# A change to a kernel

A Trainium2 kernel in raw Bass. Each change is traced through the code before it is run; then its result is given, and at the end why.

## The inputs

The reference program's inputs, by name, type and shape:

~~~text
x: float32 [1, 1024, 128]
ctx_768: float32 [1, 6404, 96]
L0_xattn_q_w: float32 [128, 128]
L0_xattn_q_b: float32 [128]
L0_xattn_k_w: float32 [96, 128]
L0_xattn_k_b: float32 [128]
L0_xattn_v_w: float32 [96, 128]
L0_xattn_v_b: float32 [128]
L0_xattn_ln_g: float32 [128]
L0_xattn_ln_b: float32 [128]
L0_xattn_tln_g: float32 [96]
L0_xattn_tln_b: float32 [96]
L0_ffn_norm_w: float32 [128]
L0_ffn_w1: float32 [512, 128]
L0_ffn_w3: float32 [512, 128]
L0_ffn_w2: float32 [128, 512]
L0_ffn_gate_w: float32 [8, 128]
L0_ffn_a1: float32 [8, 16, 128]
L0_ffn_b1: float32 [8, 512, 16]
L0_ffn_a3: float32 [8, 16, 128]
L0_ffn_b3: float32 [8, 512, 16]
L0_ffn_a2: float32 [8, 16, 512]
L0_ffn_b2: float32 [8, 128, 16]
~~~

## The kernel

This version passes the check below. Parts that the changes do not touch are left out, as marked.

~~~python
import numpy as np
import concourse.bass as bass
from concourse import mybir
from contextlib import ExitStack
def xattn_ffn(nc, x, ctx_in, q_w, q_b, k_w, k_b, v_w, v_b, ln_g, ln_b, tln_g, tln_b,
              norm_w, w1, w3, w2, gate_w, a1, b1, a3, b3, a2, b2, out):
    fp32 = mybir.dt.float32
    bf16 = mybir.dt.bfloat16
    ALU = mybir.AluOpType
    ACT = mybir.ActivationFunctionType
    AX = mybir.AxisListType
    T, D = x.shape[1], x.shape[2]
    NK, L = ctx_in.shape[1], ctx_in.shape[2]
    H = 16
    DH = D // H
    TA = T // 128
    NT = NK // 128
    NM = NT * 128
    NL = NK - NM
    HALF = T // 2
    F = w1.shape[0]
    FC = F // 128
    E, R = a1.shape[0], a1.shape[1]
    LN_EPS, RMS_EPS, LORA = 1e-5, 1e-6, 2.0
    QSCALE = float(1.0 / np.sqrt(np.float32(DH)))
    QROW = 32
    KR = QROW + 9 * DH
    VW = 32
    YW = DH + 1
    CT = 8
    CW = CT * 128
    NC = -(-NT // CT)
    MB = 512
    GT = MB // 128
    NB = -(-NM // MB)
    MAXB = NB * TA
    AHEAD = 2 * TA
    ROWS_AT = NT - 6
    PR = 5
    PAIRS = NT // 2
    LAG = 3
    MLAG = 3
    EARLY = 4
    TE = EARLY * GT
    KNR = 4
    WSTEPS = 6 + E
    TERMS = [(i, j) for i in range(3) for j in range(3)][:128 // R]
    DOWN_LAG = FC + 2
    HR = 3
    def mx_bank(b):
        return b % 2 if b < 4 else (b - 2) % 3
    LEFT_AT = 2
    def chunk(c):
        return c * CW, min(CW, NM - c * CW)
    def group(g):
        return g * MB, min(MB, NM - g * MB)
    q_parts = nc.dram_tensor("q_parts", (H, 9 * DH, T), bf16, kind="Internal").ap()
    y_parts = nc.dram_tensor("y_parts", (2, H, YW, T), fp32, kind="Internal").ap()
    la_parts = nc.dram_tensor("la_parts", (2, 3, E * R, T), bf16, kind="Internal").ap()
    lb_parts = nc.dram_tensor("lb_parts", (2, 3, E * R, F), bf16, kind="Internal").ap()
    k_parts = nc.dram_tensor("k_parts", (H, 3 * DH, NM), bf16, kind="Internal").ap()
    ctx = ExitStack()
    with ctx:
        def sb(name, shape, dt=fp32):
            return ctx.enter_context(nc.sbuf_tensor(name, shape, dt))
        def pb(name, shape, dt=fp32):
            return ctx.enter_context(nc.psum_tensor(name, shape, dt))
        def sem(name):
            return ctx.enter_context(nc.semaphore(name))
# ... lines 70 to 75 left out
        probs = sb("probs", [128, PR, T])
        blockmax = sb("blockmax", [128, TA, NB + 1])
        negmax = sb("negmax", [128, TA])
        mparts = sb("mparts", [128, TA, 2], bf16)
# ... lines 80 to 88 left out
        ctx_sb = space1[:, 0:NT * L].rearrange("p (j l) -> p j l", l=L)
        kn_t = space1[0:L + 1, NT * L:NT * L + KNR * MB]
        kn_t = kn_t.rearrange("p (g n) -> p g n", g=KNR)
        q_t = space1[:, NT * L + KNR * MB:NT * L + KNR * MB + T]
        lb = space1[:, 0:E * F].bitcast(bf16).rearrange("p (m e f) -> p m e f", m=2, e=E)
        b_split = space1[:, E * F:E * F + 3 * F].bitcast(bf16).rearrange("p (j n) -> p j n", j=3)
# ... lines 95 to 101 left out
        base = [w.rearrange("p (c m t) -> p c m t", c=FC, m=2)
                for w in (space1[:, E * F:2 * E * F], space2[:, 3 * T:3 * T + E * F])]
        k_split = [space2[:, 1536 * i:1536 * (i + 1)].bitcast(bf16).rearrange("p (s n) -> p s n", s=3)
                   for i in range(2)]
        q_split = space2[:, 3072:4608].bitcast(bf16).rearrange("p (s n) -> p s n", s=3)
        split_r = space2[:, 4608:5632].rearrange("p (i n) -> p i n", i=2)
        z_sb = space2[:, 5632:6656].rearrange("p (a d) -> p a d", d=D)
        xn_t = space2[:, 6656:7680]
# ... lines 110 to 128 left out
        QB, LNG, LNB, TLG, TLB, NW = range(6)
# ... lines 130 to 144 left out
        op0_w, op1_w = k_op[0][:, :].bitcast(fp32), k_op[1][:, :].bitcast(fp32)
        left_p = op0_w[:, 0:TA * H * NL].rearrange("p (a n) -> p a n", a=TA)
        left_pt = op0_w[0:H * NL, 512:512 + T]
        tmp = op0_w[:, 1536:1536 + T].rearrange("p (a d) -> p a d", a=TA)
        zt = op1_w[:, 0:T].rearrange("p (a d) -> p a d", a=TA)
        la_res = [op1_w[:, T:2 * T], op1_w[:, 0:T]]
        uv_t = op0_w[:, 0:HR * T].rearrange("p (i m t) -> p i m t", i=HR, m=2)
        v_flat = v_all[:, :, :].rearrange("p j d -> p (j d)")
        la = [w.bitcast(bf16).rearrange("p (m t) -> p m t", m=2)
              for w in [v_flat[:, e * T:(e + 1) * T] for e in range(E - 2)] +
              [v_head[i][:, :, :].rearrange("p j w -> p (j w)")[:, 0:T] for i in range(2)]]
        gt = op1_w[:, T + 2 * HALF:T + 2 * HALF + 8 * TA * E].rearrange("p (i a e) -> p i a e", i=8, a=TA)
        gs = sb("gs", [128, 8, TA])
        rden = sb("rden", [128, TA, H])
        first = sb("first", [128, E])
        SC = pb("SC", [128, 2, T])
        MX = pb("MX", [128, 3, MB])
        AC = pb("AC", [128, HALF])
        SCB = SC[:, :, :].rearrange("p a (b c) -> p (a b) c", c=MB)
        names = ("const_ready masks_ready pool_step x_in w_in qw_in cols_in ctx_in_s ctxl_in ffn_in "
                 "rows_ready masks0_ready bn_done sd_done xt_ready xn_ready q_ps q_ready q_hi q_mid q_res q_lo "
                 "cvar_done csd_done cstat_ready cn_ready cn_act_ready ct_ps kn_ready k_ps k_hi k_res k_mid k_lo "
                 "v_ps v_ready k_stored q_stored lt_ps lt_ready lk_ps lk_ready lv_ps lv_ready lrep_ready "
                 "ls_ps ls_ready prep_ps prep_ready prep_sum masked_ready "
                 "lz_ready lp_ready lpt_ps lpt_ready y_ps y_sum var1_done sd1_done zt_ready sq_done ms_done sd2_done "
                 "tn_ready tt_ps tt_ready lg_ps lg_sub lg_exp gates_ready h_ps silu_ready act_ready "
                 "bt_split b_stored b_loaded la_ps la_hi la_mid la_res_done la_ready la_stored base_ps base_ready uv_ready "
                 "down_ps down_used out_ready out_stored").split()
        S = {n: sem(n) for n in names}
        k_loaded = [[sem(f"k_loaded{i}_{c}") for c in range(NC)] for i in range(2)]
        y_stored = [sem(f"y_stored{i}") for i in range(2)]
        kg_loaded = [sem(f"kg_loaded{i}") for i in range(2)]
        y_loaded = sem("y_loaded")
        la_loaded = [sem(f"la_loaded{e}") for e in range(E)]
        q_loaded = sem("q_loaded")
        qm_loaded = sem("qm_loaded")
        st_done = sem("st_done")
        exp_done = sem("exp_done")
        pv_done = sem("pv_done")
        acc_free = sem("acc_free")
        mb_done = sem("mb_done")
        mx_done = sem("mx_done")
        m_ready = sem("m_ready")
# ... lines 188 to 194 left out
        PVC = 3
        def y_tile(a, c0, c1):
            return MX[:, a // 3, (a % 3) * H * YW + c0:(a % 3) * H * YW + c1]
        block = ctx.enter_context(nc.Block())
        @block.sync
        def _(sp):
# ... lines 201 to 221 left out
            sp.dma_start(gate_nat[:, :], gate_w).then_inc(S["ffn_in"], 16)
            for i, part in enumerate(("q_hi", "q_mid", "q_lo")):
                sp.wait_ge(S[part], 1)
                for j in range(3):
                    r0 = (3 * i + j) * DH
                    sp.dma_start(q_parts[:, r0:r0 + DH, :], q_split[:, i, :]).then_inc(S["q_stored"], 16)
            def load_q(dst, h, done):
                sp.dma_start(dst[QROW:KR, :], q_parts[h, :, :] if isinstance(h, int) else
                             q_parts[bass.ds(h, 1), :, :].rearrange("a r t -> (a r) t")).then_inc(done, 16)
            def load_k(par, h, c):
                n0, w = chunk(c)
                src = (k_parts[h, :, n0:n0 + w] if isinstance(h, int) else
                       k_parts[bass.ds(h, 1), :, n0:n0 + w].rearrange("a r n -> (a r) n"))
                for i in range(3):
                    r0 = QROW + 3 * DH * i
                    sp.dma_start(k_op[par][r0:r0 + 3 * DH, n0:n0 + w], src).then_inc(k_loaded[par][c], 16)
            def store_k(gi):
                n0, w = group(gi)
                c, o = gi // 2, (gi % 2) * MB
                sp.wait_ge(S["k_lo"], gi + 1)
                sp.wait_ge(S["k_mid"], gi + 1)
                sp.wait_ge(S["k_hi"], gi + 1)
                for j in range(3):
                    sp.dma_start(k_parts[:, j * DH:(j + 1) * DH, n0:n0 + w],
                                 k_split[c % 2][:, j, o:o + w]).then_inc(S["k_stored"], 16)
            store_k(0)
            sp.wait_ge(S["q_stored"], 9 * 16)
            load_q(q_max[0], 0, qm_loaded)
            load_q(q_exp[0], 0, q_loaded)
            for gi in range(NB):
                n0, w = group(gi)
                if gi >= 1:
                    store_k(gi)
# ... lines 255 to 257 left out
                for i in range(3):
                    r0 = QROW + 3 * DH * i
                    sp.dma_start(k_op[0][r0:r0 + 3 * DH, n0:n0 + w],
                                 k_parts[0, :, n0:n0 + w]).then_inc(kg_loaded[gi % 2], 16)
                if gi == 2:
                    sp.wait_ge(qm_loaded, 16)
# ... lines 264 to 266 left out
            def head_loads(h, par, more):
                sp.wait_ge(st_done, h * NT + 1)
                load_q(q_exp[1 - par], h + 1, q_loaded)
                if more:
                    load_q(q_max[par], h + 2, qm_loaded)
                    for c in range(NC):
                        sp.wait_ge(st_done, h * NT + min(CT * (c + 1), NT))
                        load_k(par, h + 2, c)
            def store_sums(h, par):
                sp.wait_ge(acc_free, h + 2)
                for q in range(4):
                    dst = (y_parts[q // 2, h] if isinstance(h, int) else
                           y_parts[q // 2, bass.ds(h, 1)].rearrange("a r t -> (a r) t"))
                    sp.dma_start(dst[:, (q % 2) * HALF:(q % 2 + 1) * HALF],
                                 sums[par][32 * q:32 * q + YW, :]).then_inc(y_stored[par], 16)
# ... lines 282 to 317 left out
        def _(pool):
            g = nc.gpsimd
            n = 0
            def step(ins):
                nonlocal n
                n += 1
                ins.then_inc(S["pool_step"], 1)
                pool.wait_ge(S["pool_step"], n)
            def block_mask(m, w):
                step(g.memset(m[:, :], 1.0))
                step(g.affine_select(out=m[:, :], in_=m[:, :], compare_op=ALU.is_ge, fill=0.0, base=0,
                                     pattern=[[-w, m.shape[1]]], channel_multiplier=1))
                step(g.affine_select(out=m[:, :], in_=m[:, :], compare_op=ALU.is_ge, fill=0.0, base=w - 1,
                                     pattern=[[w, m.shape[1]]], channel_multiplier=-1))
# ... lines 332 to 336 left out
            step(g.tensor_copy(ident_b[:, :], ident[:, :]))
            pool.sem_inc(S["const_ready"], 1)
            for i in range(2):
                g.memset(q_max[i][0:QROW, :], 0.0)
                g.memset(q_exp[i][0:QROW, :], 0.0)
                step(g.memset(k_op[i][0:QROW, :], 1.0))
                pool.sem_inc(S["rows_ready"], 1)
                if i == 0:
                    block_mask(head_mask, DH)
                    block_mask(left_mask, NL)
                    pool.sem_inc(S["masks0_ready"], 1)
            for e in range(E):
                g.memset(first[:, e:e + 1], float(E - e))
            block_mask(expert_mask, R)
            pool.sem_inc(S["masks_ready"], 1)
            for i in range(2):
                step(g.tensor_tensor(sum_sel[:, i, :], ident[:, 32 * i:32 * i + YW],
                                     ident[:, 64 + 32 * i:64 + 32 * i + YW], ALU.add))
            for i in range(2):
                pool.sem_inc(y_stored[i], 64)
            pool.wait_ge(S["q_mid"], 1)
            g.tensor_tensor(q_split[:, 2, :], split_r[:, :, :].rearrange("p i n -> p (i n)"),
                            q_split[:, 1, :], ALU.subtract).then_inc(S["q_lo"], 1)
            def v_copy(par, h):
                g.tensor_copy(v_head[par][:, :, 0:DH], v_all[:, :, bass.ds(h * DH, DH)]).then_inc(vh_ready, 1)
            def left_max_copy(h):
                g.tensor_copy(blockmax[:, :, NB:NB + 1], left_max[:, :, bass.ds(h, 1)]).then_inc(lm_ready, 1)
            def mparts_copy(h):
                g.tensor_copy(mparts_all[:, bass.ds(h, 1), :, :].rearrange("p h a s -> p (h a s)"),
                              mparts[:, :, :].rearrange("p a s -> p (a s)")).then_inc(ms_ready, 1)
            for st in range(1, WSTEPS + 2 + LAG):
                gi = st - 1
                if gi < NB:
                    n0, w = group(gi)
                    c, o = gi // 2, (gi % 2) * MB
                    pool.wait_ge(S["k_mid"], gi + 1)
                    g.tensor_tensor(k_split[c % 2][:, 2, o:o + w], split_r[:, gi % 2, 0:w],
                                    k_split[c % 2][:, 1, o:o + w], ALU.subtract).then_inc(S["k_lo"], 1)
                if st == 1:
                    pool.wait_ge(S["lt_ready"], 1)
                    g.tensor_copy(knl_rep[:, :, :],
                                  knl_t[:, :].unsqueeze(1).to_broadcast([L + 1, H, NL])).then_inc(S["lrep_ready"], 1)
                if st in (4, 5):
                    step(g.memset(v_head[st - 4][:, :, :], 0.0))
                    step(g.memset(v_head[st - 4][:, :, DH:DH + 1], 1.0))
                if st == 6:
                    pool.wait_ge(S["ls_ready"], 1)
                    left_max_copy(0)
                e = st - (6 + LAG - 1)
                if 0 <= e < E:
                    if e == 0:
                        pool.wait_ge(S["prep_ready"], 6)
                    if e >= 2:
                        pool.wait_ge(S["prep_ps"], 6 + e - 1)
                    g.tensor_scalar(masked[:, e % 2, :], b2_t[:, :], expert_mask[:, e:e + 1], None,
                                    ALU.mult).then_inc(S["masked_ready"], 1)
                e = st - (6 + LAG + 1)
                if 0 <= e < E:
                    pool.wait_ge(S["prep_ready"], 6 + e + 1)
                    g.tensor_tensor(w2e[:, e, :], w2e[:, e, :], w_t[:, 2, :], ALU.add).then_inc(S["prep_sum"], 1)
            pool.wait_ge(S["v_ready"], NB)
            v_copy(0, 0)
            def after_max(h, more):
                pool.wait_ge(m_ready, h + 1)
                mparts_copy(h)
                if more:
                    left_max_copy(h + 1)
            def head(h, par, more):
                pool.wait_ge(pv_done, h * PAIRS + PVC)
                v_copy(1 - par, h + 1)
                after_max(h + 1, more)
            after_max(0, True)
            pool.wait_ge(S["prep_ready"], WSTEPS)
            bt = b_t[:, :, :].rearrange("p m f -> p (m f)")
            step(g.tensor_copy(b_split[:, 0, :], bt))
            step(g.tensor_tensor(b_res, bt, b_split[:, 0, :], ALU.subtract))
            step(g.tensor_copy(b_split[:, 1, :], b_res))
            g.tensor_tensor(b_split[:, 2, :], b_res, b_split[:, 1, :], ALU.subtract).then_inc(S["bt_split"], 1)
            with pool.Fori(0, H // 2 - 1) as i:
                head(i * 2, 0, True)
                head(i * 2 + 1, 1, True)
            head(H - 2, 0, False)
            for n_h in range(2 * E * FC):
                u, c = n_h // FC, n_h % FC
                pool.wait_ge(S["silu_ready"], n_h + 1)
                if c == 0 and u >= 2:
                    pool.wait_ge(S["down_ps"], u - 1)
                g.tensor_tensor(act_t[:, u % 2, c, :], uv_t[:, n_h % HR, 0, :], uv_t[:, n_h % HR, 1, :],
                                ALU.mult).then_inc(S["act_ready"], 1)
        @block.scalar
        def _(act):
            s = nc.scalar
            vectors = ((q_b, D), (ln_g, D), (ln_b, D), (tln_g, L), (tln_b, L), (norm_w, D))
            def load_vector(i):
                v, w = vectors[i]
                act.dma_start(cols[0:w, i:i + 1], v.rearrange("(p a) -> p a", a=1)).then_inc(S["cols_in"], 16)
# ... lines 433 to 444 left out
            s.activation(xn_t, SC[:, 0, :], ACT.Identity, bias=cols[:, LNB:LNB + 1],
                         scale=cols[:, LNG:LNG + 1]).then_inc(S["xn_ready"], 1)
            act.wait_ge(S["cvar_done"], 1)
            s.activation(statl[:, 2:3], statl[:, 1:2], ACT.Sqrt)
            s.activation(stat[:, 2, 0:TE], stat[:, 1, 0:TE], ACT.Sqrt).then_inc(S["csd_done"], 1)
            def kn_evac(gi):
                n0, w = group(gi)
                act.wait_ge(S["ct_ps"], gi + 1)
                if gi >= KNR:
                    act.wait_ge(S["v_ps"], gi - KNR + 1)
                s.activation(kn_t[0:L, gi % KNR, 0:w], SCB[0:L, 0, 0:w], ACT.Identity,
                             bias=cols[0:L, TLB:TLB + 1], scale=cols[0:L, TLG:TLG + 1]).then_inc(S["kn_ready"], 1)
            kn_evac(0)
            act.wait_ge(S["q_ready"], 1)
            s.activation(q_split[:, 0, :], q_t, ACT.Copy).then_inc(S["q_hi"], 1)
            act.wait_ge(S["lt_ps"], 1)
            s.activation(knl_t[0:L, :], AC[0:L, 0:NL], ACT.Identity, bias=cols[0:L, TLB:TLB + 1],
                         scale=cols[0:L, TLG:TLG + 1]).then_inc(S["lt_ready"], 1)
            act.wait_ge(S["q_res"], 1)
            s.activation(q_split[:, 1, :], split_r[:, :, :].rearrange("p i n -> p (i n)"), ACT.Copy).then_inc(S["q_mid"], 1)
            def ctx_norm(gi):
                for j in range(gi * GT, min(gi * GT + GT, NT)):
                    ins = s.activation(ctx_sb[:, j, :], ctx_sb[:, j, :], ACT.Identity,
                                       bias=stat[:, 1, j:j + 1], scale=stat[:, 3, j:j + 1])
                ins.then_inc(S["cn_act_ready"], 1)
            def k_first(gi):
                n0, w = group(gi)
                c, o = gi // 2, (gi % 2) * MB
                act.wait_ge(S["k_ps"], gi + 1)
                if gi >= 4:
                    act.wait_ge(S["k_stored"], 48 * (gi - 3))
                s.activation(k_split[c % 2][:, 0, o:o + w], SCB[:, 2 + gi % 2, 0:w], ACT.Copy).then_inc(S["k_hi"], 1)
            def k_second(gi):
                n0, w = group(gi)
                c, o = gi // 2, (gi % 2) * MB
                act.wait_ge(S["k_res"], gi + 1)
                s.activation(k_split[c % 2][:, 1, o:o + w], split_r[:, gi % 2, 0:w], ACT.Copy).then_inc(S["k_mid"], 1)
            def v_evac(gi):
                n0, w = group(gi)
                act.wait_ge(S["v_ps"], gi + 1)
                s.activation(v_all[:, gi * GT:gi * GT + w // 128, :].rearrange("p j d -> p (j d)"),
                             AC[:, 0:w], ACT.Copy).then_inc(S["v_ready"], 1)
            def prep_evac(k):
                act.wait_ge(S["prep_ps"], k + 1)
                bank = SCB[:, 1, :]
                if k < 3:
                    ins = s.activation(w_t[:, k, :], bank, ACT.Copy)
                elif k < 5:
                    ins = s.activation(b_t[:, k - 3, :], bank, ACT.Copy, scale=LORA)
                elif k == 5:
                    s.activation(b2_t[:, :], bank[:, 0:D], ACT.Copy)
                    s.activation(a_t[:, :, :].rearrange("p m n -> p (m n)"), bank[:, 128:128 + 2 * E * R], ACT.Copy)
                    ins = s.activation(gate_t[:, :], bank[:, 384:384 + E], ACT.Copy)
                else:
                    ins = s.activation(w2e[:, k - 6, :], bank, ACT.Copy, scale=LORA)
                ins.then_inc(S["prep_ready"], 1)
            for st in range(1, WSTEPS + LAG + 1):
                if st < NB:
                    kn_evac(st)
                if st <= NB:
                    k_first(st - 1)
                if st == 2:
                    act.wait_ge(S["cvar_done"], 2)
                    s.activation(stat[:, 2, TE:NT], stat[:, 1, TE:NT], ACT.Sqrt).then_inc(S["csd_done"], 1)
                if EARLY <= st + 1 < NB:
                    if st + 1 == EARLY:
                        act.wait_ge(S["cstat_ready"], 2)
                    ctx_norm(st + 1)
                if 0 <= st - LAG - 1 < NB:
                    v_evac(st - LAG - 1)
                if st <= NB:
                    k_second(st - 1)
                if 0 <= st - LAG - 1 < WSTEPS:
                    prep_evac(st - LAG - 1)
            def m_rows(par, h):
                act.wait_ge(mt_done, h + 1)
                s.activation(q_exp[par][0:2, :], MX[0:2, 2, :].bitcast(bf16), ACT.Copy).then_inc(mrow_ready, 1)
            act.sem_inc(exp_done, 2)
            act.sem_inc(acc_free, 1)
            m_rows(0, 0)
            def head(h, par, next_max):
                for j in range(NT):
# ... lines 527 to 529 left out
                    if not next_max and j == LEFT_AT + 4:
                        act.wait_ge(S["lpt_ps"], 1)
                        s.activation(left_pt, MX[0:H * NL, 0:2, :].rearrange("p a b -> p (a b)"),
                                     ACT.Copy).then_inc(S["lpt_ready"], 1)
                    if j == ROWS_AT and next_max:
                        m_rows(1 - par, h + 1)
# ... lines 536 to 539 left out
                act.wait_ge(y_stored[par], 32 * (h - par) + 64)
                s.activation(sums[par][:, :], AC[:, :], ACT.Copy).then_inc(acc_free, 1)
            with act.Fori(0, H // 2 - 1) as i:
                head(i * 2, 0, True)
# ... lines 544 to 554 left out
            for hf in range(2):
                act.wait_ge(S["tt_ps"], hf + 1)
                s.activation(t_t[:, hf * HALF:(hf + 1) * HALF], SCB[:, hf, :], ACT.Copy,
                             scale=cols[:, NW:NW + 1]).then_inc(S["tt_ready"], 1)
            for m in range(2):
                act.wait_ge(S["la_ps"], m + 1)
                s.activation(la_split[m][:, 0, :], SC[:, 1 - m, :], ACT.Copy).then_inc(S["la_hi"], 1)
            for m in range(2):
                act.wait_ge(S["la_res_done"], m + 1)
                s.activation(la_split[m][:, 1, :], la_res[m], ACT.Copy).then_inc(S["la_mid"], 1)
            act.wait_ge(S["lg_sub"], 1)
            s.activation(gt[:, 1, :, :], gt[:, 0, :, :], ACT.Exp).then_inc(S["lg_exp"], 1)
            for n_b in range(4 * FC):
                hf, c, m = n_b // (2 * FC), n_b // 2 % FC, n_b % 2
                act.wait_ge(S["base_ps"], n_b + 1)
                s.activation(base[hf][:, c, m, :], SCB[:, n_b % 4, :], ACT.Copy).then_inc(S["base_ready"], 1)
            for n_h in range(2 * E * FC):
                act.wait_ge(S["uv_ready"], n_h + 1)
                s.activation(uv_t[:, n_h % HR, 0, :], uv_t[:, n_h % HR, 0, :], ACT.Silu).then_inc(S["silu_ready"], 1)
        @block.vector
        def _(dve):
            v = nc.vector
            n = 0
            def link(ins):
                nonlocal n
                n += 1
                ins.then_inc(dve_link, 1)
                dve.wait_ge(dve_link, n)
            def stats(src, eps):
                for a in range(TA):
                    v.bn_stats(bnx[:, a, :], src[:, a, :])
                link(v.memset(statl[:, 3:4], 0.0))
                for a in range(TA):
                    v.bn_aggr(mvx[:, a, :], bnx[:, a, :])
                link(v.memset(statl[:, 3:4], 0.0))
                v.tensor_scalar(mvx[:, :, 1], mvx[:, :, 1], eps, None, ALU.add).then_inc(S["bn_done"], 1)
            def normalise(dst, src, i):
                link(v.reciprocal(rx[:, i, :], rx[:, i, :]))
                for a in range(TA):
                    ins = v.tensor_scalar(dst[:, a, :], src[:, a, :], mvx[:, a, 0:1], rx[:, i, a:a + 1],
                                          ALU.subtract, ALU.mult)
                link(ins)
            dve.wait_ge(S["x_in"], 16)
# ... lines 598 to 604 left out
            def ctx_stats(j0, j1):
                mean, var, t = stat[:, 0, j0:j1], stat[:, 1, j0:j1], stat[:, 3, j0:j1]
                link(v.tensor_tensor(mean, bn[:, j0:j1, 1], bn[:, j0:j1, 4], ALU.add))
                link(v.tensor_tensor(var, bn[:, j0:j1, 1], bn[:, j0:j1, 4], ALU.subtract))
                link(v.tensor_tensor(var, var, var, ALU.mult))
                link(v.tensor_tensor(t, bn[:, j0:j1, 2], bn[:, j0:j1, 5], ALU.add))
                link(v.tensor_scalar(t, t, 1.0 / L, LN_EPS, ALU.mult, ALU.add))
                link(v.tensor_scalar(mean, mean, 0.5, None, ALU.mult))
                v.scalar_tensor_tensor(var, var, 0.25, t, ALU.mult, ALU.add).then_inc(S["cvar_done"], 1)
            def ctx_norm(gi):
                for j in range(gi * GT, gi * GT + GT):
                    ins = v.tensor_scalar(ctx_sb[:, j, :], ctx_sb[:, j, :], stat[:, 0, j:j + 1],
                                          stat[:, 3, j:j + 1], ALU.subtract, ALU.mult)
                ins.then_inc(S["cn_ready"], 1)
            def bn_tiles(j0, j1):
                for j in range(j0, j1):
                    ins = v.bn_stats(bn[:, j, :], ctx_sb[:, j, :])
                return ins
# ... lines 623 to 627 left out
            link(v.tensor_scalar(statl[:, 1:2], statl[:, 1:2], LN_EPS, None, ALU.add))
            ctx_stats(0, TE)
            dve.wait_ge(S["csd_done"], 1)
            link(v.reciprocal(stat[:, 3, 0:TE], stat[:, 2, 0:TE]))
            link(v.reciprocal(statl[:, 3:4], statl[:, 2:3]))
            link(v.tensor_scalar(ctx_left[:, :], ctx_left[:, :], statl[:, 0:1], statl[:, 3:4],
                                 ALU.subtract, ALU.mult))
            dve.sem_inc(S["cstat_ready"], 1)
            ctx_norm(0)
            ctx_norm(1)
            dve.wait_ge(S["q_ps"], 1)
            link(v.tensor_scalar(q_t, SC[:, 1, :], cols[:, QB:QB + 1], QSCALE, ALU.add, ALU.mult))
            dve.sem_inc(S["q_ready"], 1)
            ctx_norm(2)
            dve.wait_ge(S["q_hi"], 1)
            v.tensor_tensor(split_r[:, :, :].rearrange("p i n -> p (i n)"), q_t, q_split[:, 0, :],
                            ALU.subtract).then_inc(S["q_res"], 1)
            ctx_norm(3)
            dve.wait_ge(S["ctx_in_s"], 2 * 16)
            TM = (TE + NT) // 2
            link(bn_tiles(TE, TM))
            def k_residual(gi):
                n0, w = group(gi)
                c, o = gi // 2, (gi % 2) * MB
                dve.wait_ge(S["k_hi"], gi + 1)
                if gi >= 2:
                    dve.wait_ge(S["k_lo"], gi - 1)
                else:
                    dve.wait_ge(S["q_lo"], 1)
                v.tensor_tensor(split_r[:, gi % 2, 0:w], SCB[:, 2 + gi % 2, 0:w],
                                k_split[c % 2][:, 0, o:o + w], ALU.subtract).then_inc(S["k_res"], 1)
            def left_keys(st):
                if st == 1:
                    dve.wait_ge(S["lk_ps"], 1)
                    dve.wait_ge(S["masks0_ready"], 1)
                    link(v.tensor_copy(kl_t[:, :], AC[:, 8:8 + NL]))
                    v.tensor_tensor(kl_bd[:, :, :], kl_t[:, :].unsqueeze(1).to_broadcast([128, H, NL]),
                                    head_mask[:, :].unsqueeze(2).to_broadcast([128, H, NL]),
                                    ALU.mult).then_inc(S["lk_ready"], 1)
                elif st == 2:
                    dve.wait_ge(S["lv_ps"], 1)
                    v.tensor_tensor(v_left[:, 0:D].rearrange("p (h d) -> p h d", h=H),
                                    AC[0:H * NL, 128:256].rearrange("p (h d) -> p h d", h=H),
                                    left_mask[:, :].unsqueeze(2).to_broadcast([H * NL, H, DH]), ALU.mult)
                    v.tensor_copy(v_left[:, D:D + H], left_mask[:, :]).then_inc(S["lv_ready"], 1)
                elif st == 3:
                    dve.wait_ge(S["ls_ps"], 1)
                    link(v.tensor_copy(left_scores[:, :, :].rearrange("p a n -> p (a n)"), AC[:, :]))
                    v.tensor_reduce(left_max[:, :, :], left_scores[:, :, :].rearrange("p a (h n) -> p a h n", n=NL),
                                    axis=AX.X, op=ALU.max).then_inc(S["ls_ready"], 1)
            def max_block(h, b):
                kb, a = b // TA, b % TA
                w = min(MB, NM - kb * MB)
                dve.wait_ge(mb_done, h * MAXB + b + 1)
                v.tensor_reduce(blockmax[:, a, kb:kb + 1], MX[:, mx_bank(b), 0:w], axis=AX.X,
                                op=ALU.max).then_inc(mx_done, 1)
            def max_final(h):
                dve.wait_ge(mx_done, (h + 1) * MAXB)
                dve.wait_ge(lm_ready, h + 1)
                dve.wait_ge(ms_ready, h + 1)
                v.tensor_reduce(negmax[:, :], blockmax[:, :, :], axis=AX.X, op=ALU.max,
                                negate=True).then_inc(max_link, 1)
                dve.wait_ge(max_link, h * 2 + 1)
                v.tensor_copy(mparts[:, :, 0], negmax[:, :]).then_inc(max_link, 1)
                dve.wait_ge(max_link, h * 2 + 2)
                v.tensor_tensor(mparts[:, :, 1], negmax[:, :], mparts[:, :, 0], ALU.subtract).then_inc(m_ready, 1)
            dve.sem_inc(ms_ready, 1)
            for st in range(NB + LAG):
                if 1 <= st <= NB:
                    k_residual(st - 1)
                left_keys(st)
                if st == 1:
                    link(bn_tiles(TM, NT))
                    ctx_stats(TE, NT)
                if st == 2:
                    dve.wait_ge(S["csd_done"], 2)
                    link(v.reciprocal(stat[:, 3, TE:NT], stat[:, 2, TE:NT]))
                    v.scalar_tensor_tensor(stat[:, 1, TE:NT], stat[:, 0, TE:NT], -1.0, stat[:, 3, TE:NT],
                                           ALU.mult, ALU.mult).then_inc(S["cstat_ready"], 1)
                if st >= MLAG and st - MLAG < NB:
                    for b in range((st - MLAG) * TA, (st - MLAG + 1) * TA):
                        max_block(0, b)
            max_final(0)
            for b in range(AHEAD):
                max_block(1, b)
            def head(h, more):
                for b in range(AHEAD, MAXB):
                    max_block(h + 1, b)
                max_final(h + 1)
                if more:
                    for b in range(AHEAD):
                        max_block(h + 2, b)
# ... lines 720 to 752 left out
            for a in range(TA):
                v.tensor_scalar(zt[:, a, :], x_sb[:, a, :], mvx[:, a, 0:1], rx[:, 0, a:a + 1],
                                ALU.subtract, ALU.mult).then_inc(S["zt_ready"], 1)
            dve.wait_ge(S["sq_done"], 1)
            v.tensor_scalar(gs[:, 0, :], gs[:, 0, :], 1.0 / D, RMS_EPS, ALU.mult, ALU.add).then_inc(S["ms_done"], 1)
# ... lines 758 to 763 left out
            for m in range(2):
                dve.wait_ge(S["la_hi"], m + 1)
                v.tensor_tensor(la_res[m], SC[:, 1 - m, :], la_split[m][:, 0, :], ALU.subtract).then_inc(S["la_res_done"], 1)
            for m in range(2):
                dve.wait_ge(S["la_mid"], m + 1)
                v.tensor_tensor(la_split[m][:, 2, :], la_res[m], la_split[m][:, 1, :], ALU.subtract).then_inc(S["la_ready"], 1)
            def over_e(col):
                return col.unsqueeze(2).to_broadcast([128, TA, E])
            def e_max(dst, src):
                link(v.tensor_reduce(dst, src, axis=AX.X, op=ALU.max))
# ... lines 774 to 776 left out
            e_max(gs[:, 1, :], lg)
            v.tensor_tensor(gt[:, 0, :, :], lg, over_e(gs[:, 1, :]), ALU.subtract).then_inc(S["lg_sub"], 1)
            dve.wait_ge(S["lg_exp"], 1)
            link(v.tensor_reduce(gs[:, 2, :], gt[:, 1, :, :], axis=AX.X, op=ALU.add))
# ... lines 781 to 798 left out
            def combine(u):
                e, hf = u // 2, u % 2
                dve.wait_ge(S["down_ps"], u + 1)
                for q in range(4):
                    a = hf * 4 + q
                    ins = v.scalar_tensor_tensor(x_sb[:, a, :], MX[:, u % 2, q * 128:(q + 1) * 128],
                                                 gt[:, 5, a, e:e + 1], x_sb[:, a, :], ALU.mult, ALU.add)
                link(ins)
                dve.sem_inc(S["down_used"], 1)
# ... lines 808 to 824 left out
        def _(pe):
# ... lines 826 to 831 left out
            pe.wait_ge(S["xn_ready"], 2)
            pe.wait_ge(S["qw_in"], 16)
            for hf in range(2):
                ins = p.matmul(SC[:, 1, hf * HALF:(hf + 1) * HALF], qw_sb[:, :],
                               xn_t[:, hf * HALF:(hf + 1) * HALF], start=True, stop=True)
            ins.then_inc(S["q_ps"], 1)
            def ctx_transpose(gi):
                if gi < EARLY:
                    pe.wait_ge(S["cn_ready"], gi + 1)
                else:
                    pe.wait_ge(S["cn_act_ready"], gi - EARLY + 1)
                if gi >= 1:
                    pe.wait_ge(S["kn_ready"], gi)
                for j in range(gi * GT, min(gi * GT + GT, NT)):
                    o = (j - gi * GT) * 128
                    ins = p.transpose(SCB[0:L, 0, o:o + 128], ctx_sb[:, j, :], ident[:, :])
                ins.then_inc(S["ct_ps"], 1)
            def k_project(gi):
                n0, w = group(gi)
                pe.wait_ge(S["kn_ready"], gi + 1)
                if gi >= 2:
                    pe.wait_ge(S["k_res"], gi - 1)
                p.matmul(SCB[:, 2 + gi % 2, 0:w], kw_sb[:, :], kn_t[:, gi % KNR, 0:w],
                         start=True, stop=True).then_inc(S["k_ps"], 1)
            def v_project(gi):
                n0, w = group(gi)
                if gi == 0:
                    pe.wait_ge(S["ls_ready"], 1)
                else:
                    pe.wait_ge(S["v_ready"], gi)
                for o in range(0, w, 128):
                    ins = p.matmul(AC[:, o:o + 128], kn_t[:, gi % KNR, o:o + 128], vw_sb[:, :],
                                   start=True, stop=True)
                ins.then_inc(S["v_ps"], 1)
            def prep(k):
                bank = SCB[:, 1, :]
                if k == 0:
                    pe.wait_ge(S["ffn_in"], 16 * 16)
                else:
                    pe.wait_ge(S["prep_ready"], k)
                if k < 3:
                    for c in range(FC):
                        ins = p.transpose(bank[:, c * 128:(c + 1) * 128], w_nat[:, k, c * 128:(c + 1) * 128], ident[:, :])
# ... lines 875 to 877 left out
                elif k == 5:
# ... lines 879 to 881 left out
                    ins = p.transpose(bank[:, 384:384 + E], gate_nat[:, :], ident[0:E, 0:E])
                else:
                    e = k - 6
                    pe.wait_ge(S["masked_ready"], e + 1)
# ... lines 886 to 889 left out
            def max_block(par, h, b):
                kb, a = b // TA, b % TA
                n0, w = group(kb)
                if a == 0 and isinstance(h, int) and h == 0:
                    pe.wait_ge(kg_loaded[kb % 2], 48 * (kb // 2 + 1))
                elif a == 0 and kb % 2 == 0:
                    pe.wait_ge(k_loaded[par][kb // 2], (h + par) * 24)
                if b == 0:
                    pe.wait_ge(qm_loaded, (h + 1) * 16)
                at_start = isinstance(h, int) and h == 0
                if b == 4:
                    if not at_start:
                        pe.wait_ge(mrow_ready, h)
                elif b in (2, 3):
                    pe.wait_ge(mx_done, h * MAXB + b - 1)
                elif not (at_start and b < 2):
                    pe.wait_ge(mx_done, h * MAXB + b - 2)
                p.matmul(MX[:, mx_bank(b), 0:w], q_max[par][0:KR, a * 128:(a + 1) * 128],
                         k_op[par][0:KR, n0:n0 + w], start=True, stop=True).then_inc(mb_done, 1)
            def max_transpose(h):
                pe.wait_ge(m_ready, h + 1)
                for a in range(TA):
                    ins = p.transpose(MX[0:2, 2, :].bitcast(bf16)[:, a * 128:(a + 1) * 128], mparts[:, a, :],
                                      ident_b[:, :])
                ins.then_inc(mt_done, 1)
            ctx_transpose(0)
            pe.wait_ge(S["csd_done"], 1)
            pe.wait_ge(S["cstat_ready"], 1)
            p.transpose(AC[0:L, 0:NL], ctx_left[:, :], ident[0:NL, 0:NL]).then_inc(S["lt_ps"], 1)
            pe.wait_ge(S["q_ready"], 1)
            pe.wait_ge(S["w_in"], 4 * 16)
            for st in range(NB + LAG):
                stream = []
                if st >= MLAG and st - MLAG < NB:
                    stream = [lambda b=b: max_block(0, 0, b) for b in range((st - MLAG) * TA, (st - MLAG + 1) * TA)]
                if st == MLAG:
                    pe.wait_ge(S["rows_ready"], 1)
                if st + 1 < NB and not stream:
                    ctx_transpose(st + 1)
                for block in stream[0:2]:
                    block()
                if st < NB:
                    k_project(st)
                for block in stream[2:4]:
                    block()
                if st + 1 < NB and stream:
                    ctx_transpose(st + 1)
                if st >= LAG:
                    v_project(st - LAG)
                for block in stream[4:6]:
                    block()
                if st >= LAG:
                    prep(st - LAG)
                for block in stream[6:8]:
                    block()
                if st == 0:
                    pe.wait_ge(S["lt_ready"], 1)
                    p.matmul(AC[:, 8:8 + NL], kw_sb[:, :], knl_t[:, :], start=True, stop=True).then_inc(S["lk_ps"], 1)
                elif st == 1:
                    pe.wait_ge(S["lk_ready"], 1)
                    pe.wait_ge(S["lrep_ready"], 1)
                    p.matmul(AC[0:H * NL, 128:256], knl_rep[:, :, :].rearrange("p h n -> p (h n)"), vw_sb[:, :],
                             start=True, stop=True).then_inc(S["lv_ps"], 1)
                elif st == 2:
                    pe.wait_ge(S["lv_ready"], 1)
                    for a in range(TA):
                        ins = p.matmul(AC[:, a * H * NL:(a + 1) * H * NL], q_t[:, a * 128:(a + 1) * 128],
                                       kl_bd[:, :, :].rearrange("p h n -> p (h n)"), start=True, stop=True)
                    ins.then_inc(S["ls_ps"], 1)
            for k in range(NB, WSTEPS):
                prep(k)
            pe.wait_ge(S["rows_ready"], 2)
            max_transpose(0)
            for b in range(AHEAD):
                max_block(1, 1, b)
            pe.wait_ge(S["prep_ready"], WSTEPS)
            pe.wait_ge(S["k_res"], NB)
            pe.wait_ge(S["v_ready"], NB)
            pe.sem_inc(pv_done, PVC)
            def scores(par, h, j):
                if j == 0:
                    pe.wait_ge(mrow_ready, h + 1)
                    pe.wait_ge(q_loaded, (h + 1) * 16)
                pe.wait_ge(exp_done, h * NT + j + 1)
                for hf in range(2):
                    ins = p.matmul(SC[:, j % 2, hf * HALF:(hf + 1) * HALF], k_op[par][0:KR, j * 128:(j + 1) * 128],
                                   q_exp[par][0:KR, hf * HALF:(hf + 1) * HALF], start=True, stop=True)
                ins.then_inc(st_done, 1)
            def v_products(par, h, k):
                if k == 0:
                    pe.wait_ge(vh_ready, h + 1)
                    pe.wait_ge(acc_free, h + 1)
                pe.wait_ge(exp_done, h * NT + 2 * k + 2 + 2)
                for q in range(4):
                    j, hf = 2 * k + q // 2, q % 2
                    ins = p.matmul(AC[32 * q:32 * q + VW, :], v_head[par][:, j, :],
                                   probs[:, j % PR, hf * HALF:(hf + 1) * HALF],
                                   start=(k == 0), stop=(k == PAIRS - 1))
                ins.then_inc(pv_done, 1)
            def left_transposes():
                pe.wait_ge(S["lp_ready"], 1)
                for a in range(TA):
                    ins = p.transpose(MX[0:H * NL, a // 4, (a % 4) * 128:(a % 4 + 1) * 128], left_p[:, a, :],
                                      ident[:, :])
                ins.then_inc(S["lpt_ps"], 1)
# ... lines 995 to 1010 left out
            def y_last(a):
                q, hf = slice(a % 4 * 128, (a % 4 + 1) * 128), a // 4
                p.matmul(y_tile(a, D - DH, D), sums[1][:, q], sum_sel[:, hf, 0:DH],
                         start=False, stop=False, skip_group_check=True)
                return p.matmul(y_tile(a, D + H - 1, D + H), sums[1][:, q], sum_sel[:, hf, DH:YW],
                                start=False, stop=True, skip_group_check=True)
            def head(par, h, next_max, more):
                stream = []
                if not next_max:
                    stream = [lambda: None] * 12 + [left_transposes] + [lambda: None] * 46
                    for a in range(TA):
                        stream += [lambda a=a: y_products(a), lambda: None]
                else:
                    stream += [lambda b=b: max_block(1 - par, h + 1, b) for b in range(AHEAD, MAXB)]
                    if more:
                        stream += [lambda b=b: max_block(par, h + 2, b) for b in range(2)]
                        stream += [lambda: max_transpose(h + 1)]
                        stream += [lambda b=b: max_block(par, h + 2, b) for b in range(2, AHEAD)]
                    else:
                        stream += [lambda: max_transpose(h + 1)]
                at = 0
                def some(slot):
                    nonlocal at
                    upto = min(-(-(MAXB + 1) * (slot + 1) // (4 * PAIRS)), len(stream))
                    while at < upto:
                        stream[at]()
                        at += 1
# ... lines 1038 to 1082 left out
            def up(u, c):
                e, hf = u // 2, u % 2
                n_h = u * FC + c
                if n_h >= 2:
                    pe.wait_ge(S["uv_ready"], n_h - 1)
                if hf == 0 and c == 0:
                    pe.wait_ge(la_loaded[e], 6 * 16)
                for m in range(2):
                    ins = p.matmul(SC[:, n_h % 2, m * HALF:(m + 1) * HALF], lb[:, m, e, c * 128:(c + 1) * 128],
                                   la[e][:, m, hf * HALF:(hf + 1) * HALF], start=True, stop=True)
                ins.then_inc(S["h_ps"], 1)
            def down(u, q):
                e = u // 2
                if q == 0:
                    pe.wait_ge(S["act_ready"], (u + 1) * FC)
                    if u >= 2:
                        pe.wait_ge(S["down_used"], u - 1)
                for c in range(FC):
                    ins = p.matmul(MX[:, u % 2, q * 128:(q + 1) * 128], act_t[:, u % 2, c, q * 128:(q + 1) * 128],
                                   w2e[:, e, c * 128:(c + 1) * 128], start=(c == 0), stop=(c == FC - 1))
                if q == 3:
                    ins.then_inc(S["down_ps"], 1)
# ... lines 1105 to 1110 left out
_INS = ['x', 'ctx_768', 'L0_xattn_q_w', 'L0_xattn_q_b', 'L0_xattn_k_w', 'L0_xattn_k_b', 'L0_xattn_v_w',
# ... lines 1112 to 1114 left out
def kernel(**inputs):
# ... lines 1116 to 1119 left out
    for name in _INS:
        a = np.ascontiguousarray(inputs[name])
        arrays[f"in_{name}"] = a
        args.append(nc.dram_tensor(f"in_{name}", a.shape, mybir.dt.from_np(a.dtype), kind="ExternalInput").ap())
    out = nc.dram_tensor("out_0", tuple(inputs["x"].shape), mybir.dt.float32, kind="ExternalOutput").ap()
# ... lines 1125 to 1128 left out
~~~

## The check

Each version is built for the chip and then run in the instruction-level simulator with its race detector on. The run must end, and the outputs must be finite and agree with the reference within bounds. A version can fail by a data race, a semaphore race, a deadlock, NaN or inf, wrong values, a read of memory that it has not written, or a refusal by the build. The simulator fills memory that was never written with NaN and refuses most reads of bytes that still belong to an earlier tile.

## Change 1, to the kernel above

~~~diff
--- before.py
+++ after.py
@@ -163,7 +163,7 @@
         SCB = SC[:, :, :].rearrange("p a (b c) -> p (a b) c", c=MB)
         names = ("const_ready masks_ready pool_step x_in w_in qw_in cols_in ctx_in_s ctxl_in ffn_in "
                  "rows_ready masks0_ready bn_done sd_done xt_ready xn_ready q_ps q_ready q_hi q_mid q_res q_lo "
-                 "cvar_done csd_done cstat_ready cn_ready cn_act_ready ct_ps kn_ready k_ps k_hi k_res k_mid k_lo "
+                 "k_copied cvar_done csd_done cstat_ready cn_ready cn_act_ready ct_ps kn_ready k_ps k_hi k_res k_mid k_lo "
                  "v_ps v_ready k_stored q_stored lt_ps lt_ready lk_ps lk_ready lv_ps lv_ready lrep_ready "
                  "ls_ps ls_ready prep_ps prep_ready prep_sum masked_ready "
                  "lz_ready lp_ready lpt_ps lpt_ready y_ps y_sum var1_done sd1_done zt_ready sq_done ms_done sd2_done "
@@ -369,6 +369,11 @@
                 if gi < NB:
                     n0, w = group(gi)
                     c, o = gi // 2, (gi % 2) * MB
+                    pool.wait_ge(S["k_hi"], gi + 1)
+                    pool.wait_ge(S["k_copied"], gi + 1)
+                    g.tensor_tensor(split_r[:, gi % 2, 0:w], split_r[:, gi % 2, 0:w],
+                                    k_split[c % 2][:, 0, o:o + w], ALU.subtract).then_inc(S["k_res"], 1)
+                if gi < NB:
                     pool.wait_ge(S["k_mid"], gi + 1)
                     g.tensor_tensor(k_split[c % 2][:, 2, o:o + w], split_r[:, gi % 2, 0:w],
                                     k_split[c % 2][:, 1, o:o + w], ALU.subtract).then_inc(S["k_lo"], 1)
@@ -474,6 +479,10 @@
                 if gi >= 4:
                     act.wait_ge(S["k_stored"], 48 * (gi - 3))
                 s.activation(k_split[c % 2][:, 0, o:o + w], SCB[:, 2 + gi % 2, 0:w], ACT.Copy).then_inc(S["k_hi"], 1)
+                act.wait_ge(S["q_lo"], 1)
+                if gi >= 2:
+                    act.wait_ge(S["k_lo"], gi - 1)
+                s.activation(split_r[:, gi % 2, 0:w], SCB[:, 2 + gi % 2, 0:w], ACT.Copy).then_inc(S["k_copied"], 1)
             def k_second(gi):
                 n0, w = group(gi)
                 c, o = gi // 2, (gi % 2) * MB
@@ -646,16 +655,6 @@
             dve.wait_ge(S["ctx_in_s"], 2 * 16)
             TM = (TE + NT) // 2
             link(bn_tiles(TE, TM))
-            def k_residual(gi):
-                n0, w = group(gi)
-                c, o = gi // 2, (gi % 2) * MB
-                dve.wait_ge(S["k_hi"], gi + 1)
-                if gi >= 2:
-                    dve.wait_ge(S["k_lo"], gi - 1)
-                else:
-                    dve.wait_ge(S["q_lo"], 1)
-                v.tensor_tensor(split_r[:, gi % 2, 0:w], SCB[:, 2 + gi % 2, 0:w],
-                                k_split[c % 2][:, 0, o:o + w], ALU.subtract).then_inc(S["k_res"], 1)
             def left_keys(st):
                 if st == 1:
                     dve.wait_ge(S["lk_ps"], 1)
@@ -693,8 +692,6 @@
                 v.tensor_tensor(mparts[:, :, 1], negmax[:, :], mparts[:, :, 0], ALU.subtract).then_inc(m_ready, 1)
             dve.sem_inc(ms_ready, 1)
             for st in range(NB + LAG):
-                if 1 <= st <= NB:
-                    k_residual(st - 1)
                 left_keys(st)
                 if st == 1:
                     link(bn_tiles(TM, NT))
@@ -850,7 +847,7 @@
                 n0, w = group(gi)
                 pe.wait_ge(S["kn_ready"], gi + 1)
                 if gi >= 2:
-                    pe.wait_ge(S["k_res"], gi - 1)
+                    pe.wait_ge(S["k_copied"], gi - 1)
                 p.matmul(SCB[:, 2 + gi % 2, 0:w], kw_sb[:, :], kn_t[:, gi % KNR, 0:w],
                          start=True, stop=True).then_inc(S["k_ps"], 1)
             def v_project(gi):
@@ -963,7 +960,7 @@
             for b in range(AHEAD):
                 max_block(1, 1, b)
             pe.wait_ge(S["prep_ready"], WSTEPS)
-            pe.wait_ge(S["k_res"], NB)
+            pe.wait_ge(S["k_copied"], NB)
             pe.wait_ge(S["v_ready"], NB)
             pe.sem_inc(pv_done, PVC)
             def scores(par, h, j):
~~~

### Trace

1. The diff, hunk by hunk.
- `names` gains `k_copied`, one more semaphore.
- The Pool loop gains a subtract per group: it waits on `k_hi` and `k_copied`, works in place on `split_r[:, gi % 2, 0:w]`, and increments `k_res`.
- The ScalarE `k_first` gains waits on `q_lo` and `k_lo` and a copy of bank `SCB[:, 2 + gi % 2]` into `split_r`, which increments `k_copied`.
- The VectorE `k_residual` is removed, with its waits on `k_hi`, `k_lo` and `q_lo`.
- Its call in the VectorE loop is removed.
- In `k_project`, PE waits on `k_copied` >= gi-1 instead of `k_res`.
- Before the heads, PE waits on `k_copied` >= NB instead of `k_res`.

2. Operand legality. The new ScalarE copy reads fp32 PSUM and writes fp32 SBUF. The new Pool instruction has SBUF operands only: `split_r` in fp32 and `k_split` in bf16. The Trainium skill, in "PSUM — Partial Sum Buffer", bars GpSimd from PSUM, and this subtract touches none. The existing `k_lo` subtract has the same operand types. The in-place output uses the same pattern as its first input, element on element.

3. Sizes, since the loops depend on NB. `SCB` splits `SC` [128, 2, T] into banks of 512, and four of them are indexed (`n_b % 4`), so T = 1024, TA = 8, HALF = 512. `base` views E*F words as (c, m, t) with c = FC and m = 2. The write `base[hf][:, c, m, :]` takes a 512-wide bank, so E*128*FC = FC*2*512 and E = 8. `la` takes `v_flat[:, e * T:(e + 1) * T]` for e in range(E - 2), reaching 6*1024 = 6144 elements. `v_flat` is `v_all` flattened, and `v_copy` copies `v_all[:, :, ...]` over all j for the head products. With D = 128 (one partition per channel), 6144 elements make 48 tiles, so NT is at least 48 and NB at least 12. A second clue: `uv_t` needs HR*T = 3072 fp32 words of `op0_w`, which is `k_op[0]` in bf16 columns, hence 6144 columns. Both views point to NB >= 12. WSTEPS = 6 + 8 = 14.

4. First trip, gi = 0. PE `k_project(0)` increments `k_ps`. ScalarE at st = 1 runs `kn_evac(1)`, then `k_first(0)`: `k_hi` = 1, then `act.wait_ge(S["q_lo"], 1)`. Could that wait be circular? `q_lo` comes from Pool after `q_mid`, and ScalarE issues `q_mid` before its loop. Pool reaches the `q_lo` subtract before its own loop. No cycle. The copy then gives `k_copied` = 1. Pool at st = 1 sees `k_hi` >= 1 and `k_copied` >= 1, and gives `k_res` = 1. ScalarE `k_second(0)` waits for 1 and gives `k_mid` = 1, after which Pool gives `k_lo` = 1.

5. Buffer reuse at gi = 2. The copy into `split_r[:, 0]` waits `k_lo` >= 1. That increment belongs to Pool's last read of slot 0 for gi = 0, and it follows `k_mid` = 1, which completes the ScalarE read. Slot 1 at gi = 1 is guarded by `q_lo`, which follows both q readers. Both slots are ordered.

6. PSUM banks 2 and 3. PE `k_project(2)` rewrites bank 2 after `k_copied` >= 1. The two readers of bank 2 are now both ScalarE, whose queue is strict FIFO, with `k_hi` ahead of `k_copied`. Pool also waits on `k_hi` separately before reading `k_split[:, 0]`. VectorE no longer reads these banks for k. With `k_copied` >= NB before `scores`, the last bank reads are done before SC is rewritten.

7. Waits lost on VectorE. `left_keys`, `max_block` and `ctx_stats` hold their own waits (`lk_ps`, `lv_ps`, `ls_ps`, `mb_done`, `csd_done`). None of them reads `split_r` or `k_split`, so the lost waits guarded only the lost instruction.

8. Middle trips: Pool now produces `k_res`, so everything Pool waits for must be available without ScalarE first passing a later `k_second`. Pool at st = 6 waits `ls_ready` for `left_max_copy(0)`. It comes from VectorE st = 3 after PE st = 2, well behind. At st = 6 Pool has already issued `k_res` = 6. PE and VectorE need nothing beyond that for `ls_ready`, so this closes.

9. Pool at st = 8. It handles gi = 7: `k_res` = 8, then `k_lo` = 8 after `k_mid` >= 8. Then `e = st - (6 + LAG - 1)` = 8 - 8 = 0, and `if e == 0: pool.wait_ge(S["prep_ready"], 6)`. Which ScalarE trip brings `prep_ready` to 6? `prep_evac(st - LAG - 1)` calls `prep_evac(5)` at st = 9; at st = 8 it calls `prep_evac(4)`, leaving `prep_ready` = 5.

10. ScalarE at st = 9, in body order: `kn_evac(9)`, `k_first(8)`, `ctx_norm(10)`, `v_evac(5)`, `k_second(8)`, `prep_evac(5)`. With NB >= 12 the condition `st <= NB` holds, so `k_second(8)` runs before `prep_evac(5)`. It holds `act.wait_ge(S["k_res"], gi + 1)`, that is `k_res` >= 9.

11. Who gives `k_res` = 9? After the change the only increment is Pool's new subtract, and the ninth is at Pool st = 9, gi = 8. Pool is at st = 8 waiting for `prep_ready` 6. ScalarE waits for `k_res` 9 before it can issue `prep_evac(5)`. The cycle is Pool(st 8) -> `prep_ready` 6 -> ScalarE `prep_evac(5)` -> behind `k_second(8)` -> `k_res` 9 -> Pool(st 9). No other engine increments either semaphore in the printed lines, and `prep_ready` is incremented by `prep_evac` alone. Some lines of the Pool and ScalarE parts are left out, but both loops are printed whole.

12. Does the old code have the cycle? There `k_residual(8)` on VectorE waited `k_hi` >= 9 and `k_lo` >= 7. Pool had given `k_lo` = 7 at st = 7, so `k_res` 9 needed nothing from Pool st = 9. `k_second(8)` passed, and then `prep_evac(5)` released Pool. The move to Pool is what closes the cycle.

13. Does anything fail earlier? Through group 7 the new accesses are ordered by steps 4 to 6, and PE runs ahead only within its waits. The cycle depends on a threshold of NB >= 9, and step 3 puts NB at 12 or more. It is independent of timing, since each wait sits in program order on its engine.

14. Weighing: no race or illegal operand was found. The circular wait between Pool's `prep_ready` 6 and ScalarE's `k_res` 9 is certain on every schedule. The forecast is a hang, with PE, VectorE and SP then stopping behind these two engines.

Verdict before the run: it deadlocks (chance of passing: 3 in 100).

### Result

The version deadlocked.

~~~text
DeadlockException: Deadlock detected!
simulate(): machine quiescent with 22 timeline(s) still parked — deadlock:
  core 0 I-1140: parked on SemWait { wait: SyncWait { sync_type: semaphore, id: 132, ant_name: Some("k_res"), wait_mode: sem_ge_imm, wait_value: Some(9), wait_reg: None }, receive_overhead_ns: 8 }
  core 0 I-181: parked on SemWait { wait: SyncWait { sync_type: semaphore, id: 134, ant_name: Some("k_lo"), wait_mode: sem_ge_imm, wait_value: Some(9), wait_reg: None }, receive_overhead_ns: 0 }
  core 0 I-2690: parked on SemWait { wait: SyncWait { sync_type: semaphore, id: 223, ant_name: Some("mb_done"), wait_mode: sem_ge_imm, wait_value: Some(55), wait_reg: None }, receive_overhead_ns: 7 }
[cut]
~~~

## Trying a fix

Steps 9 to 11 found it: `k_res` 9 in the message is `k_second(8)` on ScalarE, and `k_lo` 9 is a follower. Pool must ask for `prep_ready` 6 one trip later, behind its ninth `k_res`. Shifting the masking does this and keeps the residual on Pool.

~~~diff
--- before.py
+++ after.py
@@ -388,5 +388,5 @@
                     pool.wait_ge(S["ls_ready"], 1)
                     left_max_copy(0)
-                e = st - (6 + LAG - 1)
+                e = st - (6 + LAG)
                 if 0 <= e < E:
                     if e == 0:
~~~

Masking now starts at Pool st = 9, after `k_res` 9 and `k_lo` 9, so `k_second(8)` and `prep_evac(5)` can run. PE's `prep(6)` at st = 9 needs that mask, while ScalarE's st = 9 needs PE only through st = 8, so no new cycle closes. Later masks keep the same order, and the eighth falls at st = 16, inside the loop. The remaining risk is a race hidden by the hang, or a wait in a left-out line. Chance of passing: 87 in 100.

The patched version passed the check.

The run confirms that the shifted masking breaks the cycle, with no race or new hang; the patched version was not run on a chip. It cures the fault and keeps the residual on Pool. It gives up one trip of lead for masking. "Pool must ask" is too strong: in ScalarE's loop, `prep_evac(st - LAG - 1)` placed ahead of `k_second(st - 1)` should also break the cycle, untried.

## Why change 1 failed

The rule comes from the code: semaphore waits and the increments that stand behind them in program order, on two or more in-order streams, may not form a cycle. In the original, VectorE's `k_residual(8)` needed from Pool only `k_lo` >= 7, which kept the same Pool wait harmless. A chip would hang too, since those semaphores have no other source in the printed lines; not run.

The trace in hindsight. The forecast was right. Steps 9 to 11 decided it, and step 12 correctly names why the earlier kernel escaped.

Step 3's "NB at 12 or more" rests on inference from the two views. The message supports what is needed: a park on `k_res` >= 9 means that group 8 exists, so NB >= 9. `mb_done` 55 with TA = 8 is block index 54 of head 0, in key group 6, which fits too.

Two side remarks are inexact, and neither bears on the forecast. Step 2 gives the `k_lo` subtract the same operand types, but only the inputs match: it writes bf16 `k_split`, while the new one writes fp32 `split_r`. Step 7 lists `ctx_stats` among the parts with their own waits, but it holds no cross-engine wait; `csd_done` guards the reciprocal at st = 2. The result settles the threshold doubt, and the patched version bears out steps 4 to 7 in the simulator only.

To carry over. When a producing step moves to another engine inside a staggered loop, take each wait already in that engine's loop body and check at which trip its producer runs, and whether that producer stands, directly or through another engine, behind a wait on an increment that the moved step gives only later in its new engine's program order.
